# A change to a kernel

A Trainium2 kernel in raw Bass. Each change is traced through the code before it is run; then its result is given, and at the end why.

## The inputs

The reference program's inputs, by name, type and shape:

~~~text
L0_attn_x: float32 [4, 1024, 256]
L0_attn_w_qkv: float32 [768, 256]
L0_attn_w_proj: float32 [256, 256]
L0_attn_b_proj: float32 [256]
L0_attn_q_gamma: float32 [16]
L0_attn_q_beta: float32 [16]
L0_attn_k_gamma: float32 [16]
L0_attn_k_beta: float32 [16]
L0_ffn_w_gate: int32 [768, 256]
L0_ffn_w_up: int32 [768, 256]
L0_ffn_w_down: int32 [256, 768]
L1_attn_w_qkv: float32 [256, 768]
L1_attn_w_out: float32 [256, 256]
L1_attn_head_scales: float32 [8]
L1_ffn_norm_weight: float32 [256]
L1_ffn_router_weight: float32 [16, 256]
L1_ffn_router_bias: float32 [16]
L1_ffn_fc1_weight: float32 [12, 1024, 256]
L1_ffn_fc1_bias: float32 [12, 1024]
L1_ffn_fc2_weight: float32 [12, 256, 1024]
L1_ffn_fc2_bias: float32 [12, 256]
L1_ffn_constant_vectors: float32 [2, 256]
~~~

## The kernel

This version passes the check below. Parts that the changes do not touch are left out, as marked.

~~~python
from contextlib import ExitStack
import numpy as np
import concourse.bass as bass
from concourse import mybir
F32 = mybir.dt.float32
BF16 = mybir.dt.bfloat16
I32 = mybir.dt.int32
U32 = mybir.dt.uint32
ALU = mybir.AluOpType
ACT = mybir.ActivationFunctionType
AX = mybir.AxisListType
P = 128
BATCH, SEQ, DIM = 4, 1024, 256
TOKENS = BATCH * SEQ
TILES = TOKENS // P
TPB = SEQ // P
CD = DIM // P
BLK = 512
TPK = BLK // P
BLOCKS = TOKENS // BLK
# ... lines 21 to 23 left out
E, CAP = 16, 512
SLOT_COLS = 256 + 4
H0, D0 = 16, 16
G0 = 4
HG0 = H0 // G0
QK0_EPS = 1e-6
VS0 = 32
QK_COLS = 2 * H0 * D0
# ... lines 32 to 38 left out
C_IDENT, C_MASK_Q, C_MASK_K, C_BEFORE, C_COS, C_SIN, C_IOTA, C_DIRS, C_NAMES, C_SPARE = np.cumsum(
# ... lines 40 to 48 left out
    half = D0 // 2
# ... lines 50 to 53 left out
    for at, table in ((C_COS, cos), (C_SIN, sin)):
# ... lines 55 to 63 left out
class Alloc:
# ... lines 65 to 73 left out
    def sem(self, name):
        self.sems.append(self.nc.alloc_semaphore(f"{self.phase}_{name}"))
# ... lines 76 to 81 left out
        self.nc, self.phase, self.end = nc, phase, nc.sbuf_usable_end // 32 * 32
# ... lines 83 to 85 left out
def phase_qkv0(nc, d, keep, stacks, shared):
    with ExitStack() as ctx:
        a = Alloc(nc, ctx, "a")
        const = keep["const"]
        ident = const[:, C_IDENT:C_IDENT + P]
# ... lines 91 to 111 left out
        QK = [a.ps(f"QK{i}", [P, QK_COLS]) for i in range(2)]
        V = a.ps("V", [P, DIM])
        YT = [a.ps(f"YT{i}", [P, QK_BLK, P]) for i in range(2)]
# ... lines 115 to 125 left out
        yt_ready, hi_done, lo_done = (a.sem(n) for n in ("yt_ready", "hi_done", "lo_done"))
# ... lines 127 to 133 left out
        def _(sp):
# ... lines 135 to 140 left out
            def store(b, h, pieces=1):
                for k in range(pieces):
                    sp.wait_ge(lo_done, b * TPB + h * TPK + (k + 1) * TPK // pieces)
# ... lines 144 to 172 left out
        def _(pool):
# ... lines 174 to 195 left out
        def _(pe):
            pe.wait_ge(centred, 1)
            def qk(b, t):
# ... lines 199 to 204 left out
                for c in range(CD):
                    mm = pe.matmul(QK[t % 2][:], xT[:, h, c, at:at + P], wT[:, c, 0:QK_COLS],
                                   start=(c == 0), stop=(c == CD - 1))
                mm.then_inc(qk_ready, 1)
            def values(b, t):
                n = b * TPB + t
                h, at = t // TPK, (t % TPK) * P
                if not (first(b) and t < 1):
                    pe.wait_ge(v_done, n)
                for c in range(CD):
                    mm = pe.matmul(V[:], xT[:, h, c, at:at + P], wT[:, c, QK_COLS:3 * DIM],
                                   start=(c == 0), stop=(c == CD - 1))
                mm.then_inc(v_ready, 1)
            def turn(b, t):
                n = b * TPB + t
                pe.wait_ge(y_done, n + 1)
                if not (first(b) and t < 2):
                    pe.wait_ge(lo_done, n - 1)
                for i in range(QK_BLK):
                    mm = pe.matmul(YT[t % 2][:, i], y[:, t % 4, i * P:(i + 1) * P], ident, is_transpose=True,
                                   start=(i == 0), stop=(i == QK_BLK - 1), skip_group_check=True)
                mm.then_inc(yt_ready, 1)
# ... lines 227 to 248 left out
        def _(act):
            for h in range(2):
                act.sem_inc(parts_out[h], 16)
# ... lines 252 to 254 left out
            act.activation(neg[:], ident, ACT.Copy, scale=-1.0).then_inc(neg_set, 1)
            act.wait_ge(vaug_set, 1)
            def steps(b, lo, hi):
                for k in range(lo, hi):
# ... lines 259 to 267 left out
                    if old:
# ... lines 269 to 271 left out
                        act.activation(at[:, 0], YT[t % 2][:], ACT.Copy).then_inc(hi_done, 1)
                        act.wait_ge(turned_low, n - 2)
                        act.activation(at[:, 1], YT[t % 2][:], ACT.Copy).then_inc(lo_done, 1)
                    if k < TPB:
# ... lines 276 to 281 left out
                        act.activation(vaug[:, k % 4, :, 0:D0], V[:].rearrange("p (h c) -> p h c", h=H0),
                                       ACT.Copy).then_inc(v_done, 1)
# ... lines 284 to 290 left out
        def _(dve):
# ... lines 292 to 379 left out
        self.outT = nc.alloc_sbuf_tensor_at("x_outT", [P, SEQ // BLK, BLK], F32, offset=top - 4 * 1024)
# ... lines 381 to 415 left out
class Stacks0:
# ... lines 417 to 422 left out
    def add(self, a, buffers):
        for i in buffers:
            self.q.append(self.shared.q0 if i == 0 else a.sb(f"qst{i}", [P, PAIRS0, SEQ], F32R))
            self.k.append(self.shared.k0 if i == 0 else a.sb(f"kst{i}", [P, PAIRS0, SEQ], F32R))
            self.v.append(self.shared.v0[i] if i < 2 else a.sb(f"vst{i}", [P, TPB, G0, VS0]))
            self.qk_in.append(a.sem(f"q_in{i}"))
            self.v_in.append(a.sem(f"v_in{i}"))
    def load(self, sp, d, b, hg, what="qkv"):
# ... lines 431 to 439 left out
        if "v" in what:
            src = d["v0"][tok, hg * G0 * VS0:(hg + 1) * G0 * VS0].rearrange("(t p) c -> p t c", p=P)
            sp.dma_start(self.v[hg][:].rearrange("p t j c -> p t (j c)"), src).then_inc(self.v_in[hg], 16)
def phase_attention0(nc, d, keep, weights, stacks, shared):
    HALVES = SEQ // BLK
    ROUNDS = HALVES * TPB
    UNITS = ROUNDS * G0
    TPH = TPB // HALVES
    HALF_STEPS = PAIRS0 * TPH * R0
    ORDER = [0, 2, 1, 3]
    STEPS = HALVES * HALF_STEPS
    GROUPS = BATCH * HG0
# ... lines 452 to 457 stand in the diff
    K = len(PAIRS1) * D0
    KM = K + HALVES1
    BUFS = HG0
    MROWS = R0 * PAIRS0 * HALVES1 * TPH
    ROW_DMAS = 16 * R0 * PAIRS0
    ONES_DMAS = 16 * BUFS * R0
    ZERO_ROWS = 4
    def place(s):
        return s + sum(s >= first for first in TURN_UNITS)
    def bank(s):
        return place(s) % SBANKS
# ... lines 469 to 475 stand in the diff
        return g == GROUPS - 1 and s >= WIDE_FROM
    def head_of(g, s):
        return s % G0 if g == GROUPS - 1 and s // G0 > WIDE_FROM // G0 else ORDER[s % G0]
    def exps_before(at):
        return sum(place(s) < at for s in range(UNITS)) - sum(place(s) - LAPS >= at for s in range(UNITS))
    def step_at(x):
        return x // HALF_STEPS, x // (R0 * PAIRS0) % TPH, x // R0 % PAIRS0, R0 - 1 - x % R0
    with ExitStack() as ctx:
        a = Alloc(nc, ctx, "b", stacks.alloc)
        stacks.add(a, range(stacks.EARLY, BUFS))
        qst, kst, vst, q_in, v_in = stacks.q, stacks.k, stacks.v, stacks.qk_in, stacks.v_in
        ident = keep["const"][:, C_IDENT:C_IDENT + P]
        probs = a.sb("probs", [P, RING, BLK])
        outT = shared.outT
        maxima = a.sb("maxima", [P, HALVES, R0 * PAIRS0, TPH])
        mhalves = a.sb("mhalves", [P, P // MROWS, R0 * PAIRS0, HALVES1, TPH])
        mrows = a.sb("mrows", [HALVES * MROWS, P])
        ones = a.sb("ones", [HALVES1, 1, SEQ])
        zero = a.sb("zero", [P, ZERO_ROWS * SLOT_COLS])
        PM = [a.ps(f"PM{i}", [P, HALVES, BLK]) for i in range(MTILES)]
        PS = [a.ps(f"PS{i}", [P, BLK]) for i in range(SBANKS)]
        PO = a.ps("PO", [P, BLK])
        PT = PS[TURN_PLACES[0] % SBANKS][:, 0:P]
        WIDE = [*(tile[:, kh] for tile in PM for kh in range(HALVES)),
                *(PS[b][:] for b in (bank(WIDE_FROM - 2), bank(WIDE_FROM - 1), TURN_PLACES[0] % SBANKS))]
        def score_bank(g, s):
            return WIDE[(s - WIDE_FROM) % WBANKS] if wide(g, s) else PS[bank(s)][:]
# ... lines 503 to 506 left out
        scores, exped, pv_done, out_copied = (a.sem(n) for n in ("scores", "exped", "pv_done", "out_copied"))
        out_stored = [a.sem(f"out_stored{i}") for i in range(HALVES)]
        zeroed, zero_out = a.sem("zeroed"), a.sem("zero_out")
        FIRST_TOKENS, MORE_TOKENS = slice(0, SEQ), slice(SEQ, (BATCH - 1) * SEQ)
# ... lines 511 to 518 left out
        def _(sp):
            def rows(u):
                g, half = u // HALVES, u % HALVES
                sp.wait_ge(m_copied, u + 1)
                for r in range(R0):
                    for p in range(PAIRS0):
                        at, first_row = r * ROWS0 + K, half * MROWS + (r * PAIRS0 + p) * HALVES1 * TPH
                        sp.dma_start(qst[g % BUFS][at:at + HALVES1, p, half * BLK:(half + 1) * BLK].bitcast(F32),
                                     mrows[first_row:first_row + HALVES1 * TPH, :]).then_inc(rows_in, 16)
            def store(g, half):
                b, hg = g // HG0, g % HG0
                sp.wait_ge(out_copied, g * HALVES + half + 2)
                last = (g, half) == (GROUPS - 1, HALVES - 1)
                sp.dma_start(d["att0"][hg, :, b * SEQ + half * BLK:b * SEQ + (half + 1) * BLK], outT[:, half])\
                  .then_inc(shared.last_stored if last else out_stored[half], 16)
            sp.wait_ge(shared.qkv_stored, shared.QKV_DMAS)
            stacks.load(sp, d, 0, 1)
            rows(0)
            for g in range(GROUPS):
                if g > 0:
                    store(g - 1, 1)
                rows(HALVES * g + 1)
# ... lines 541 to 551 stand in the diff
                store(g, 0)
                if g + 1 < GROUPS:
                    rows(HALVES * (g + 1))
                if g == 0:
                    stacks.load(sp, d, 0, 3)
                if g == HG0:
                    for half in range(HALVES):
# ... lines 559 to 563 left out
                if g == GROUPS - 3:
                    sp.wait_ge(zero_out, 16 * ZERO_DMAS)
                    for half in range(HALVES):
# ... lines 567 to 572 left out
            for half in range(HALVES):
# ... lines 574 to 576 left out
        def _(pool):
# ... lines 578 to 581 left out
            for i in range(BUFS):
# ... lines 583 to 587 left out
            def cut_maxima(u):
                half = u % HALVES
# ... lines 590 to 598 left out
            for u in range(TURNS):
# ... lines 600 to 619 left out
                if u == TURNS - 2:
                    pool.wait_ge(shared.bproj_in, 16)
                    for n in range(2):
                        pool.wait_ge(shared.xin_in[n], 16)
                        pool.tensor_tensor(shared.xin[:, n], shared.xin[:, n],
                                           shared.bproj[:].unsqueeze(1).to_broadcast([P, TPK, DIM]), ALU.add)\
                            .then_inc(shared.biased, 1)
            assert (TURNS - FIRST_BLANKS) * BLANKS >= ZERO_DMAS
            pool.wait_ge(zero_out, 16 * ZERO_DMAS)
# ... lines 629 to 635 stand in the diff
                n, buf, first = g * STEPS + x, g % BUFS, half * BLK + t * P
                at = slice(r * ROWS0, r * ROWS0 + K)
                if kh == 0:
                    pe.wait_ge(max_taken, n + 1)
                mm = pe.matmul(PM[n % MTILES][:, kh], qst[buf][at, p, first:first + P],
                               kst[buf][at, p, kh * BLK:(kh + 1) * BLK], start=True, stop=True)
                if kh == HALVES - 1:
                    mm.then_inc(max_scores, 1)
            def max_products(g, x):
                if x == 0:
                    pe.wait_ge(q_in[g % BUFS], (g // BUFS + 1) * turns)
                for kh in range(HALVES):
                    max_product(g, x, kh)
# ... lines 649 to 664 stand in the diff
                if s == 0:
                    pe.wait_ge(v_in[g % BUFS], (g // BUFS + 1) * 16)
                if s % (UNITS // HALVES) == 0:
                    pe.wait_ge(rows_in, (HALVES * g + half + 1) * ROW_DMAS)
                p, r = head_of(g, s) // R0, head_of(g, s) % R0
                free, w = place(s) - SBANKS, s - WIDE_FROM
                if wide(g, s):
                    if w < MTILES * HALVES:
                        pe.wait_ge(max_taken, MTILES + TURNS * HALF_STEPS)
                    elif w == WBANKS - 1:
                        pe.wait_ge(m_copied, TURNS)
                    else:
                        pe.wait_ge(exped, g * UNITS + s - WBANKS + (w < WBANKS) + 1 + SBANKS)
                elif free == TURN_PLACES[0]:
                    pe.wait_ge(m_copied, HALVES * g + 2)
                elif free == TURN_PLACES[1] and g + 1 < GROUPS:
                    pe.wait_ge(m_copied, HALVES * g + 3)
                else:
                    pe.wait_ge(exped, g * UNITS + exps_before(free + 1) + SBANKS)
                at = slice(r * ROWS0, r * ROWS0 + KM)
                pe.matmul(score_bank(g, s), kst[g % BUFS][at, p, kt * P:(kt + 1) * P],
                          qst[g % BUFS][at, p, half * BLK:(half + 1) * BLK], start=True, stop=True).then_inc(scores, 1)
                x = AHEAD + s // HALVES
                ahead, x = g + x // STEPS, x % STEPS
                if ahead < GROUPS:
# ... lines 690 to 707 stand in the diff
            for x in range(HALF_STEPS + LEAD, AHEAD):
                max_products(0, x)
# ... lines 710 to 723 stand in the diff
            act.sem_inc(out_copied, 1)
            for half in range(HALVES):
                act.sem_inc(out_stored[half], 16)
            def copy_rows(u):
                mine = slice(u % HALVES * MROWS, (u % HALVES + 1) * MROWS)
                act.wait_ge(m_turned, u + 1)
                if u >= HALVES:
# ... lines 731 to 743 stand in the diff
                for s in range(UNITS):
# ... lines 745 to 753 stand in the diff
        def _(dve):
            dve.sem_inc(max_taken, MTILES)
            def take(n):
                half, t, p, r = step_at(n % STEPS)
                if n % HALF_STEPS == 0 and n // HALF_STEPS >= HALVES:
                    dve.wait_ge(m_cut, n // HALF_STEPS - 1)
                dve.wait_ge(max_scores, n + 1)
                dve.tensor_reduce(maxima[:, half, r * PAIRS0 + p, t:t + 1], PM[n % MTILES][:].rearrange("p h n -> p (h n)"),
                                  AX.X, ALU.max).then_inc(max_taken, 1)
            for n in range(TURNS * HALF_STEPS):
# ... lines 764 to 787 left out
HPS = SEQ // BLK
def lagged(b, h, lag):
    m = h - lag
    if m >= HPS or (first(b) and m < 0):
        return None
    return b * HPS + m, m % 2, first(b)
# ... lines 794 to 867 left out
def phase_ffn0(nc, d, keep, weights, shared):
    with ExitStack() as ctx:
        a = Alloc(nc, ctx, "c", weights.alloc)
        const = keep["const"]
        ident = const[:, C_IDENT:C_IDENT + P]
# ... lines 873 to 876 left out
        LATE_TOKENS = slice((BATCH - 1) * SEQ, TOKENS)
# ... lines 878 to 881 left out
        x1 = a.sb("x1", [P, 2, TPK, DIM])
        x1T = a.sb("x1T", [P, HALVES1, CD, BLK], F32R)
# ... lines 884 to 895 left out
        TR = [a.ps(f"TR{i}", [P, BLK]) for i in range(2)]
        PG = [a.ps(f"PG{i}", [P, BLK]) for i in range(2)]
        PU = [a.ps(f"PU{i}", [P, BLK]) for i in range(2)]
        PO = [a.ps(f"PO{i}", [P, BLK]) for i in range(2)]
        QK = [PG[0], PG[1], PU[0], PU[1]]
        prep, vset = a.sem("prep"), a.sem("vset")
        seen = a.sem("seen")
        names = ("weighed", "att2_high", "att2_low", "projected", "summed1",
                 "stat1", "aggr1", "std1", "rstd1", "x1_done", "x1_turned", "x1_high", "x1_low", "gated", "upped", "silu", "hidden", "h_high", "h_low",
                 "downed", "summed2", "stat2", "aggr2", "std2", "rstd2", "x2_done", "x2_turned", "x2_high", "x2_low",
                 "qk_ready", "hi_done", "lo_done", "v_ready", "v_copied")
        S = {n: a.sem(n) for n in names}
        x2_out = [a.sem(f"x2_out{i}") for i in range(2)]
        halves_out = a.sem("halves_out")
# ... lines 910 to 915 stand in the diff
            def step(b, h):
                if now := lagged(b, h, 0):
                    n, i, new = now
                    if n == 0:
                        sp.wait_ge(shared.last_stored, 16)
                        sp.dma_start(totals[:], shared.totals_of(d, LATE_TOKENS)).then_inc(totals_in, 16)
# ... lines 922 to 924 left out
                    if n == BLOCKS - HPS:
                        sp.wait_ge(shares_out, 16)
                    if not new:
# ... lines 928 to 931 left out
                if (b, h) == (BATCH - 1, HPS):
# ... lines 933 to 935 left out
                    sp.wait_ge(S["weighed"], BLOCKS)
                    load_keys1(sp, d, 0, shared.q1, shared.k1, shared.q1_in)
                    sp.wait_ge(S["summed1"], BLOCKS * TPK)
                    load_values1(sp, d, 0, shared.v1[0], shared.v1_in)
                if now := lagged(b, h, 2):
                    n, i, new = now
                    tok = slice(n * BLK, (n + 1) * BLK)
                    sp.wait_ge(S["x2_done"], (n + 1) * TPK)
                    sp.dma_start(d["x2"][tok, :].rearrange("(p t) c -> p (t c)", p=P), x2[:, i].rearrange("p t c -> p (t c)"))\
                      .then_inc(x2_out[i] if n < BLOCKS - 1 else shared.ffn_stored, 16)
            block_pipeline(sp, step, LAG)
            for k in range(4):
                sp.wait_ge(S["lo_done"], BLOCKS * 4 + k + 1)
# ... lines 949 to 953 left out
            sp.wait_ge(halves_out, 16 * BLOCKS)
        @block.gpsimd
        def _(pool):
# ... lines 957 to 964 left out
            def step(b, h):
                if (now := lagged(b, h, 0)) and not now[2]:
                    n, i, new = now
# ... lines 968 to 970 left out
                if now := lagged(b, h, 1):
                    n, i, new = now
# ... lines 973 to 978 left out
        def _(pe):
            def turn(out, src, count):
                for c in range(CD):
                    for t in range(TPK):
                        mm = pe.transpose(out[c][:, t * P:(t + 1) * P], src[:, t, c * P:(c + 1) * P], ident)
                    mm.then_inc(count, 1)
            def product(out, lhs, rhs, chunks):
                for k, (left, right) in enumerate(PAIRS1):
                    for c in range(chunks):
                        mm = pe.matmul(out, lhs(left, c), rhs(right, c), start=(k == 0 and c == 0),
                                       stop=(k == len(PAIRS1) - 1 and c == chunks - 1))
                return mm
# ... lines 991 to 996 stand in the diff
                    turn(TR, x2[:, i], S["x2_turned"])
            def turn_x1(b, h):
                if now := lagged(b, h, 0):
                    n, i, new = now
                    pe.wait_ge(S["x1_done"], (n + 1) * TPK)
                    if lagged(b, h, 2):
                        pe.wait_ge(S["lo_done"], n * 4)
                    turn(PG, x1[:, i], S["x1_turned"])
            def step(b, h):
                now = lagged(b, h, 1)
                if now:
                    n, i, new = now
                    pe.wait_ge(S["x1_low"], (n + 1) * CD)
                    if not (new and i == 0):
                        pe.wait_ge(S["lo_done"], n * 4)
                for k in range(HC):
                    if k == 3:
                        turn_x2(b, h)
                    if now:
                        if not (new and i == 0 and k < 2):
                            pe.wait_ge(S["hidden"], n * HC + k - 1)
                        for w, out, done in ((wgate, PG, "gated"), (wup, PU, "upped")):
                            product(out[k % 2][:], lambda s, c: w[:, s, c, k * P:(k + 1) * P], lambda s, c: x1T[:, s, c, :],
                                    CD).then_inc(S[done], 1)
                if now := lagged(b, h, 0):
                    n, i, new = now
                    pe.wait_ge(S["att2_low"], (n + 1) * CD)
                    for t in range(TPK):
# ... lines 1025 to 1028 left out
                        product(PO[t % 2][:, 0:DIM], lambda s, c: att2T[:, s, c, t * P:(t + 1) * P],
                                lambda s, c: wproj[:, s, c, :], CD).then_inc(S["projected"], 1)
                if now := lagged(b, h, 2):
                    n, i, new = now
                    pe.wait_ge(S["x2_low"], (n + 1) * CD)
                    pe.wait_ge(S["hidden"], (n + 2) * HC if lagged(b, h, 1) else BLOCKS * HC)
# ... lines 1035 to 1049 left out
                for t in range(TPK):
                    if t == TPK // 2:
                        turn_x1(b, h)
                    if now:
                        n, i, new = now
# ... lines 1055 to 1065 left out
        def _(act):
            for i in range(2):
                act.sem_inc(v_out[i], 16)
            act.sem_inc(halves_out, 16)
            act.wait_ge(prep, 1)
            act.activation(warm[:], eps[:], ACT.Sqrt)
            def deviation(which, i, n, count, done):
                act.wait_ge(S[count], (n + 1) * TPK)
                act.activation(std[:, which], moments[:, which, :, 1], ACT.Sqrt, bias=eps[:, 0:1]).then_inc(S[done], 1)
            def high_halves(n, xT, banks, name):
                for c in range(CD):
                    act.wait_ge(S[name + "_turned"], n * CD + c + 1)
                    act.activation(xT[:, 0, c], banks[c][:], ACT.Copy).then_inc(S[name + "_high"], 1)
            def step(b, h):
                gated = lagged(b, h, 1)
                for k in range(HC):
                    if k == 3 and (now := lagged(b, h, 2)):
                        high_halves(now[0], x2T, TR, "x2")
                    if k == 2 and (now := lagged(b, h, 0)) and now[0] > 0:
                        n, i, new = now
                        act.wait_ge(S["weighed"], n + 1)
                        act.wait_ge(S["projected"], n * TPK)
                        for c in range(CD):
                            act.activation(att2T[:, 0, c], att[:, c], ACT.Copy).then_inc(S["att2_high"], 1)
                    if gated:
                        n, i, new = gated
                        act.wait_ge(S["gated"], n * HC + k + 1)
                        if not (new and i == 0 and k < 2):
                            act.wait_ge(S["hidden"], n * HC + k - 1)
                        act.activation(gate[:, k % 2], PG[k % 2][:], ACT.Silu).then_inc(S["silu"], 1)
                if now := lagged(b, h, 2):
                    n, i, new = now
                    act.wait_ge(v_out[i], stored(b, h, 2))
                    if n == 0:
                        act.wait_ge(prep, PREP)
                    for t in range(TPK):
                        act.wait_ge(S["v_ready"], n * TPK + t + 1)
                        act.activation(vaug[:, i, :, t, :, 0:D1],
                                       PO[t % 2][:, 0:DIM].rearrange("p (g j c) -> p g j c", g=HG1, j=G1),
                                       ACT.Copy).then_inc(S["v_copied"], 1)
# ... lines 1106 to 1115 stand in the diff
                    act.wait_ge(S["v_copied"], (n + 1) * TPK)
                    act.dma_start(values1(d, n // HPS)[:, :, i].rearrange("g p c -> p g c"),
                                  vaug[:, i].rearrange("p g t j c -> p g (t j c)"))\
                       .then_inc(v_out[i] if n < BLOCKS - 1 else shared.ffn_stored, 16)
                    if n < BLOCKS - 1:
# ... lines 1121 to 1126 stand in the diff
            for i in range(2):
                dve.sem_inc(x2_out[i], 16)
            dve.sem_inc(S["lo_done"], 4)
            dve.sem_inc(S["weighed"], 1)
            dve.sem_inc(S["att2_high"], CD)
            dve.sem_inc(S["att2_low"], CD)
            def moments_of(which, src, n, count, done):
# ... lines 1134 to 1137 left out
                dve.sem_inc(seen, 1)
# ... lines 1139 to 1152 left out
            def weigh(b, h):
                if (now := lagged(b, h, 0)) and now[0] > 0:
                    n, i, new = now
# ... lines 1156 to 1160 left out
            def step(b, h):
                gated = lagged(b, h, 1)
                for k in range(HC):
                    if k == 0:
                        weigh(b, h)
                    if k == 3 and (now := lagged(b, h, 2)):
# ... lines 1167 to 1169 left out
                    if gated:
                        n, i, new = gated
# ... lines 1172 to 1178 left out
                if now := lagged(b, h, 0):
                    n, i, new = now
                    dve.wait_ge(shared.biased, n + 1)
                    for t in range(TPK):
                        dve.wait_ge(S["projected"], n * TPK + t + 1)
                        dve.tensor_tensor(s1[:, t], xin[:, i, t], PO[t % 2][:, 0:DIM], ALU.add).then_inc(S["summed1"], 1)
                    moments_of(0, s1[:], n, "summed1", "1")
                if now := lagged(b, h, 2):
                    n, i, new = now
                    dve.wait_ge(halves_out, n * 16 + 16)
                    for k in range(4):
# ... lines 1190 to 1192 left out
                        dve.tensor_tensor(halves[:, 1, k], QK[k][:], halves[:, 0, k], ALU.subtract)\
                           .then_inc(S["lo_done"], 1)
                if now := lagged(b, h, 0):
                    n, i, new = now
                    norm(0, s1[:], x1[:, i], n, "1", "x1_done")
                now = lagged(b, h, 1)
                for t in range(TPK):
                    if t == TPK // 2 and (other := lagged(b, h, 0)):
                        low_halves(other[0], x1T, [bank[:] for bank in PG], "x1")
                    if now:
                        n, i, new = now
                        dve.wait_ge(S["downed"], n * TPK + t + 1)
                        dve.tensor_tensor(s2[:, t], x1[:, i, t], PO[t % 2][:, 0:DIM], ALU.add).then_inc(S["summed2"], 1)
                if now:
                    moments_of(1, s2[:], now[0], "summed2", "2")
                if now := lagged(b, h, 1):
                    n, i, new = now
# ... lines 1210 to 1232 left out
class Routed:
    def __init__(self, nc, ctx, shared):
# ... lines 1235 to 1237 left out
        self.sums_in = [a.sem(f"sums_in{n}") for n in range(BLOCKS)]
# ... lines 1239 to 1244 left out
class Routing:
    UNITS = [(0, TPB), (TPB, TPB), (2 * TPB, TPB), (3 * TPB, TPK), (3 * TPB + TPK, TPK)]
    ORIGINS = [48, 96, 144, 185]
    STEPS = 20
# ... lines 1249 to 1256 left out
    SEND_COPY = 24
# ... lines 1258 to 1260 left out
    SCATTER = 47
    BEHIND = SCATTER - SEND_COPY
# ... lines 1263 to 1285 left out
        self.before = a.sb("before", [P, P], BF16)
# ... lines 1287 to 1332 left out
        first, count = cls.UNITS[u]
# ... lines 1334 to 1384 left out
    def send_sums(self, sp, outT, g, half):
# ... lines 1386 to 1388 left out
        for j in range(G1):
            rows = slice(j * P // G1, (j + 1) * P // G1)
            sp.dma_start(self.totals[rows, half], outT[j * VS1 + D1:j * VS1 + D1 + 1, half]).then_inc(self.totals_in[half], 16)
# ... lines 1392 to 1421 left out
    def wait_shares_free(self, sp, b):
        sp.wait_ge(self.logits_ready, self.parts_through(b if b + 1 < BATCH else len(self.UNITS) - 1))
# ... lines 1424 to 1426 left out
    def multiply(self, pe, ident, spare, u, k):
# ... lines 1428 to 1430 left out
        if n is not None:
# ... lines 1432 to 1437 left out
            for t in range(TPK):
                for c in range(CD):
                    mm = pe.matmul(out[:, t // 2, t % 2 * DIM:(t % 2 + 1) * DIM],
                                   self.sums[b % 2][:, n % HPS, c, t * P:(t + 1) * P],
                                   self.wout[:, c, :], start=(c == 0), stop=(c == CD - 1))
            mm.then_inc(self.projected, 1)
        n = self.block_at(u, k, self.TURN)
        if n is not None:
# ... lines 1446 to 1449 left out
            for c in range(CD):
                for t in range(TPK):
                    mm = pe.transpose(out[:, c, t * P:(t + 1) * P], self.tokens.x3[:, n * TPK + t, c * P:(c + 1) * P], ident)
            mm.then_inc(self.x3_turned, 1)
        if part := self.part_at(u, k):
# ... lines 1455 to 1460 left out
            for t in part[1]:
                i, at = (start + t) // TPK % HPS, (start + t) % TPK * P
                for c in range(CD):
                    mm = pe.matmul(out[:, 0, t * E:(t + 1) * E], self.x3T[b % 2][:, i, c, at:at + P],
                                   self.wrn[:, c, :], start=(c == 0), stop=(c == CD - 1))
            mm.then_inc(self.logits_ready, 1)
# ... lines 1467 to 1502 left out
    def choose(self, dve, u, k):
# ... lines 1504 to 1520 left out
        for i, first in enumerate(self.STATS[:len(self.blocks(u))]):
# ... lines 1522 to 1535 left out
        if n is not None:
            dve.wait_ge(self.stat, (n + 1) * TPK)
            dve.sem_inc(self.seen, 1)
# ... lines 1539 to 1585 left out
        if k == self.EXPS + 1:
# ... lines 1587 to 1593 left out
            dve.sem_inc(self.seen, 1)
        for tile in self.tiles_at(u, k, self.CHOICE + 5):
            t = tile % TPB
            best = dve.max(self.best[:, t], self.prob[:, t])
            if tile == start + count - 1:
                best.then_inc(step, 1)
                past(7)
                dve.sem_inc(self.seen, 1)
# ... lines 1602 to 1673 left out
    def send(self, pool, d, u, k):
        start, count = self.UNITS[u]
        if self.SCATTER <= k < self.SCATTER + count * TOP_K:
            t, c = (start + (k - self.SCATTER) // TOP_K) % TPB, (k - self.SCATTER) % TOP_K
            if k == self.SCATTER:
                pool.wait_ge(self.routed, u + 1)
                pool.wait_ge(self.xn_done, start + count)
                pool.sem_inc(self.pool_seen, 1)
# ... lines 1682 to 1703 left out
def experts(nc, ctx, d, keep, weights, tokens, shared, banks):
    ST = CAP // P
    PLAIN = E_MLP - E_COPY
    TR, PH, PY = banks
    WARM = (50, 8)
    a, over = Alloc(nc, ctx, "f", shared.alloc), Overlay(nc, "f")
    ident = keep["const"][:, C_IDENT:C_IDENT + P]
# ... lines 1711 to 1769 left out
    def sync(sp):
# ... lines 1771 to 1802 left out
        sp.wait_ge(out_done, 16 * BLOCKS)
        sp.wait_ge(last_out, 16 * ST)
    def tensor(pe):
        def turn(s, i):
            n = s * 2 + i
            pe.wait_ge(x_in[i], (s + 1) * 16)
            for c in range(CD):
                if not is_first(s, i):
                    pe.wait_ge(x_low, (n - 1) * CD + c + 1)
                for t in range(ST):
                    mm = pe.transpose(TR[c][:, t * P:(t + 1) * P], x[:, i, t, c * P:(c + 1) * P], ident)
                mm.then_inc(turned, 1)
        def up(s, i):
# ... lines 1816 to 1818 left out
            for f in range(FC):
# ... lines 1820 to 1822 left out
                for k, (w, half) in enumerate(((w1_high, 0), (w1_high, 1), (w1_low, 0))):
                    for c in range(CD):
                        mm = pe.matmul(PH[f % 4][:], w[:, c, at], xT[:, half, c, :], start=(k == 0 and c == 0),
                                       stop=(k == 2 and c == CD - 1))
                mm.then_inc(h_ready, 1)
        def down(n, i, new):
            pe.wait_ge(w2_done, n + 1)
            for t in range(ST):
# ... lines 1831 to 1833 left out
                for f in range(FC):
                    if t == 0:
                        pe.wait_ge(h_left, n * FC + f + 1)
                    for k, (hidden, w) in enumerate(((h_high, w2_high), (h_low, w2_high), (h_high, w2_low))):
                        mm = pe.matmul(PY[t % 2][:], hidden[:, f, at], w[:, i, f, :], start=(f == 0 and k == 0),
                                       stop=(f == FC - 1 and k == 2))
                mm.then_inc(y_ready, 1)
# ... lines 1841 to 1855 left out
    def scalar(act):
# ... lines 1857 to 1864 left out
        def scale(n, i):
            for t in range(ST):
                act.wait_ge(y_done, n * ST + t + 1)
                act.activation(y[:, i, t], y[:, i, t], ACT.Copy, scale=coef[:, i, t:t + 1]).then_inc(y_scaled, 1)
                if isinstance(n, int) and n == 0:
                    scale_plain(t)
        def body(s, i):
            n = s * 2 + i
            for c in range(CD):
                act.wait_ge(turned, n * CD + c + 1)
                act.activation(xT[:, 0, c], TR[c][:], ACT.Copy).then_inc(x_high, 1)
# ... lines 1876 to 1904 left out
    def gpsimd(pool):
        pool.sem_inc(y_free, 2)
# ... lines 1907 to 1916 left out
        pool.wait_ge(tokens.x3_out, 16 * (BLOCKS - HPS))
        pool.wait_ge(tokens.last_x3_out, 16 * HPS)
        for n in range(LAST):
# ... lines 1920 to 1925 left out
            for t in range(ST):
                pool.wait_ge(y_scaled, n * ST + t + 1)
                pool.sem_inc(pool_seen, 1)
                add(y[:, i, t], to[:, i, t:t + 1])
            pool.wait_ge(sent, 16 * (n + 1) * (ST + 1) + (16 if n > 0 else -16))
            pool.sem_inc(y_free, 1)
# ... lines 1932 to 1949 left out
        pool.wait_ge(out_done, 16 * BLOCKS)
        for t in range(ST):
            pool.wait_ge(last_normed, t + 1)
            pool.sem_inc(pool_seen, 1)
# ... lines 1954 to 2073 left out
def phase_layer1(nc, d, keep, weights, tokens, shared):
    K = len(PAIRS1) * D1
    KM = K + HALVES1
    BUFS = HG1
    GROUPS = BATCH * HG1
    RING = 8
    SBANKS, MTILES = 3, 2
    STEP_LIST = [(qt, kh) for qt in range(TPB) for kh in range(qt // TPK + 1)]
    ROUND_LIST = [(half, kt) for half in range(HPS) for kt in range((half + 1) * TPK)]
    STEPS, ROUNDS = len(STEP_LIST), len(ROUND_LIST)
    UNITS = ROUNDS * G1
# ... lines 2085 to 2120 left out
    with ExitStack() as ctx:
        a = Alloc(nc, ctx, "d", shared.alloc)
        const = keep["const"]
        ident = const[:, C_IDENT:C_IDENT + P]
        qst = [shared.q1] + [a.sb(f"qst{i}", [P, G1, SEQ], F32R) for i in range(1, BUFS)]
        kst = [shared.k1] + [a.sb(f"kst{i}", [P, G1, SEQ], F32R) for i in range(1, BUFS)]
        vst = shared.v1 + [a.sb(f"vst{i}", [P, TPB, G1, VS1]) for i in range(2, BUFS)]
        probs = a.sb("probs", [P, RING, BLK])
        outT = a.sb("outT", [P, HPS, BLK])
# ... lines 2130 to 2135 left out
        PM = [a.ps(f"PM{i}", [P, G1, BLK]) for i in range(MTILES)]
        PS = [a.ps(f"PS{i}", [P, BLK]) for i in range(SBANKS)]
        PO = a.ps("PO", [P, BLK])
        PT = PS[TURN_PLACE % SBANKS][:, 0:P]
        setup, ones_set = a.sem("setup"), a.sem("ones_set")
        q_in = [shared.q1_in] + [a.sem(f"q_in{i}") for i in range(1, BUFS)]
# ... lines 2142 to 2146 left out
        scores, exped, masked, pv_done, out_copied = (
# ... lines 2148 to 2159 left out
        def _(sp):
# ... lines 2161 to 2212 left out
        def _(pe):
            pe.sem_inc(pv_done, RING // G1)
            pe.wait_ge(setup, 2)
            def max_product(g, t, j):
# ... lines 2217 to 2222 left out
                mm = pe.matmul(PM[n % MTILES][:, j, 0:w], qst[g % BUFS][0:K, j, qt * P:(qt + 1) * P],
                               kst[g % BUFS][0:K, j, kh * BLK:kh * BLK + w], start=True, stop=not diagonal)
                if j == G1 - 1:
                    if diagonal:
                        for i in range(G1):
                            mm = pe.matmul(PM[n % MTILES][:, i, w - P:w], identb, mask_q, start=False, stop=True)
# ... lines 2229 to 2232 left out
            def values(g, r):
                half, kt = ROUND_LIST[r]
                q0, w = queries(half, kt)
                if r == 0:
                    pe.wait_ge(v_in[g % BUFS], (g // BUFS + 1) * 16)
                if DIAGONAL[r]:
                    pe.wait_ge(masked, g * MASKS + masks_through(r))
                else:
                    pe.wait_ge(exped, g * UNITS + (r + 1) * G1 + SBANKS)
                if kt == 0:
                    pe.wait_ge(out_copied, g * HPS + half + 1)
                for j in range(G1):
                    mm = pe.matmul(PO[j * VS1:(j + 1) * VS1, q0 - half * BLK:q0 - half * BLK + w],
                                   vst[g % BUFS][:, kt, j, :], probs[:, (r * G1 + j) % RING, 0:w], start=(kt == 0),
                                   stop=(kt == (half + 1) * TPK - 1), tile_position=(0, j * VS1))
                mm.then_inc(pv_done, 1)
            def slot(g, i):
                left = groups_left(g)
                half, kt = ROUND_LIST[i]
# ... lines 2252 to 2297 left out
        def _(pool):
# ... lines 2299 to 2327 left out
        def _(act):
# ... lines 2329 to 2333 left out
            def copy_out(g, half):
                act.wait_ge(pv_done, g * ROUNDS + HALF_ROUNDS[half] + RING // G1)
                if g > 0:
                    act.wait_ge(route.sums_in[half], g * route.SUM_DMAS)
                    act.wait_ge(route.totals_made[half], g)
                act.activation(outT[:, half], PO[:], ACT.Copy).then_inc(out_copied, 1)
# ... lines 2340 to 2364 left out
        def _(dve):
# ... lines 2366 to 2408 left out
def program(nc, d):
# ... lines 2410 to 2413 left out
    with ExitStack() as ctx:
        keep = {"const": ctx.enter_context(nc.sbuf_tensor("const", [P, C_COLS], F32))}
# ... lines 2416 to 2471 left out
~~~

## The check

Each version is built for the chip and then run in the instruction-level simulator with its race detector on. The run must end, and the outputs must be finite and agree with the reference within bounds. A version can fail by a data race, a semaphore race, a deadlock, NaN or inf, wrong values, a read of memory that it has not written, or a refusal by the build. The simulator fills memory that was never written with NaN and refuses most reads of bytes that still belong to an earlier tile.

## Change 1, to the kernel above

~~~diff
--- before.py
+++ after.py
@@ -452,6 +452,9 @@
     TURNS = GROUPS * HALVES
     AHEAD = 24
     TURN_UNITS = [24, 56]
+    BURST, BEHIND = 2, 3
+    VPARTS = G0 // BURST
+    VCOLS = BLK // VPARTS
     LEAD = 3
     RING = 16
     SBANKS, MTILES = 3, 2
@@ -469,7 +472,7 @@
     TURN_PLACES = [place(first) - 1 for first in TURN_UNITS]
     LAPS = UNITS + len(TURN_UNITS)
     assert LAPS % SBANKS == 0 and HALF_STEPS % MTILES == 0 and UNITS % RING == 0
-    assert len({at % SBANKS for at in TURN_PLACES}) == 1 and all(first % G0 == 0 for first in TURN_UNITS)
+    assert len({at % SBANKS for at in TURN_PLACES}) == 1 and all(first % BURST == 0 for first in TURN_UNITS)
     WIDE_FROM = TURN_UNITS[0]
     WBANKS = MTILES * HALVES + SBANKS
     def wide(g, s):
@@ -541,11 +544,11 @@
                 if g == 0:
                     stacks.load(sp, d, 0, 2)
                 if g > 0 and (g - 1) // HG0 + 1 < BATCH:
-                    sp.wait_ge(pv_done, g * ROUNDS + RING // G0)
+                    sp.wait_ge(pv_done, (g * ROUNDS + RING // G0) * VPARTS)
                     stacks.load(sp, d, (g - 1) // HG0 + 1, (g - 1) % HG0)
                 if g == GROUPS - 2:
                     sp.wait_ge(shares_out, 16)
-                    sp.wait_ge(pv_done, g * ROUNDS + RING // G0)
+                    sp.wait_ge(pv_done, (g * ROUNDS + RING // G0) * VPARTS)
                     for n in range(2):
                         shared.load_sums(sp, d, n)
                         shared.load_tokens(sp, d, n)
@@ -629,7 +632,7 @@
             pool.wait_ge(shared.biased, 2)
         @block.tensor
         def _(pe):
-            pe.sem_inc(pv_done, RING // G0)
+            pe.sem_inc(pv_done, RING // G0 * VPARTS)
             turns = 16 * QK_DMAS0
             def max_product(g, x, kh):
                 half, t, p, r = step_at(x)
@@ -649,16 +652,18 @@
             def turn_max(u):
                 pe.wait_ge(m_cut, u + 1)
                 pe.transpose(PT, mhalves[:].rearrange("p n r i m -> p (n r i m)"), ident).then_inc(m_turned, 1)
-            def values(g, R):
+            def values(g, R, first, end):
                 half, kt = R // TPB, R % TPB
-                pe.wait_ge(exped, g * UNITS + (R + 1) * G0 + SBANKS)
-                if kt == 0:
-                    pe.wait_ge(out_copied, g * HALVES + half + 1)
+                cols = slice(first * VCOLS, end * VCOLS)
+                if first == 0:
+                    pe.wait_ge(exped, g * UNITS + (R + 1) * G0 + SBANKS)
+                    if kt == 0:
+                        pe.wait_ge(out_copied, g * HALVES + half + 1)
                 for i in range(G0):
                     j = head_of(g, R * G0 + i)
-                    mm = pe.matmul(PO[j * VS0:(j + 1) * VS0, :], vst[g % BUFS][:, kt, j, :], probs[:, (R * G0 + i) % RING],
-                                   start=(kt == 0), stop=(kt == TPB - 1), tile_position=(0, j * VS0))
-                mm.then_inc(pv_done, 1)
+                    mm = pe.matmul(PO[j * VS0:(j + 1) * VS0, cols], vst[g % BUFS][:, kt, j, :], probs[:, (R * G0 + i) % RING, cols],
+                                   start=(kt == 0 and first == 0), stop=(kt == TPB - 1 and end == VPARTS), tile_position=(0, j * VS0))
+                mm.then_inc(pv_done, end - first)
             def score(g, s):
                 R = s // G0
                 half, kt = R // TPB, R % TPB
@@ -690,18 +695,17 @@
                     if x == 0 and s % HALVES == 0:
                         pe.wait_ge(q_in[ahead % BUFS], (ahead // BUFS + 1) * turns)
                     max_product(ahead, x, s % HALVES)
-            def burst(g, R):
-                for s in range(R * G0, (R + 1) * G0):
+            def burst(g, k):
+                for s in range(k * BURST, (k + 1) * BURST):
                     score(g, s)
                 for i, first in enumerate(TURN_UNITS):
                     u = HALVES * g + 1 + i
-                    if first == (R + 1) * G0 and u < TURNS:
+                    if first == (k + 1) * BURST and u < TURNS:
                         pe.wait_ge(exped, g * UNITS + exps_before(TURN_PLACES[i] - SBANKS + 1) + SBANKS)
                         turn_max(u)
-                if R > 0:
-                    values(g, R - 1)
-                elif g > 0:
-                    values(g - 1, ROUNDS - 1)
+                of, v = (g, k - BEHIND) if k >= BEHIND else (g - 1, k - BEHIND + ROUNDS * VPARTS)
+                if of >= 0:
+                    values(of, v // VPARTS, v % VPARTS, v % VPARTS + 1)
             for x in range(HALF_STEPS + LEAD):
                 max_products(0, x)
             turn_max(0)
@@ -710,14 +714,17 @@
             pe.wait_ge(ones_set, ONES_DMAS)
             pe.wait_ge(m_copied, 1)
             for g in range(GROUPS):
-                for R in range(ROUNDS if g < GROUPS - 1 else WIDE_FROM // G0):
-                    burst(g, R)
-            s = WIDE_FROM
-            for R in range(WIDE_FROM // G0 + 1, ROUNDS + 2):
-                while s < min((R + 1) * G0, UNITS):
+                for k in range((UNITS if g < GROUPS - 1 else WIDE_FROM) // BURST):
+                    burst(g, k)
+            s, v = WIDE_FROM, WIDE_FROM // BURST - BEHIND
+            if v % VPARTS:
+                values(GROUPS - 1, v // VPARTS, v % VPARTS, VPARTS)
+            for R in range(-(-v // VPARTS), ROUNDS):
+                while s < min((R + 3) * G0, UNITS):
                     score(GROUPS - 1, s)
                     s += 1
-                values(GROUPS - 1, R - 2)
+                for part in range(VPARTS):
+                    values(GROUPS - 1, R, part, part + 1)
         @block.scalar
         def _(act):
             act.sem_inc(exped, SBANKS)
@@ -731,13 +738,13 @@
                     act.wait_ge(rows_in, (u + 1 - HALVES) * ROW_DMAS)
                 act.activation(mrows[mine], PT[mine], ACT.Copy).then_inc(m_copied, 1)
             def copy_out(g, half):
-                act.wait_ge(pv_done, g * ROUNDS + (half + 1) * TPB + RING // G0)
+                act.wait_ge(pv_done, (g * ROUNDS + (half + 1) * TPB + RING // G0) * VPARTS)
                 act.wait_ge(out_stored[half], g * 16 + 16)
                 act.activation(outT[:, half], PO[:], ACT.Copy).then_inc(out_copied, 1)
             def unit(g, s):
                 act.wait_ge(scores, g * UNITS + s + 1)
                 if s % G0 == 0:
-                    act.wait_ge(pv_done, g * ROUNDS + s // G0 + 1)
+                    act.wait_ge(pv_done, (g * ROUNDS + s // G0 + 1) * VPARTS)
                 act.activation(probs[:, s % RING], score_bank(g, s), ACT.Exp).then_inc(exped, 1)
             copy_rows(0)
             for g in range(GROUPS):
@@ -745,9 +752,9 @@
                     unit(g, s)
                     if s + 1 in TURN_UNITS and (u := HALVES * g + 1 + TURN_UNITS.index(s + 1)) < TURNS:
                         copy_rows(u)
-                    if s == G0 - 1 and g > 0:
+                    if s == BEHIND * BURST - 1 and g > 0:
                         copy_out(g - 1, 1)
-                    if s == UNITS // HALVES + G0 - 1:
+                    if s == UNITS // HALVES + (BEHIND * BURST if g < GROUPS - 1 else 2 * G0) - 1:
                         copy_out(g, 0)
             copy_out(GROUPS - 1, 1)
         @block.vector
@@ -910,6 +917,7 @@
         v_out = [a.sem(f"v_out{i}") for i in range(2)]
         PREP = 2
         LAG = 2
+        LAST_FILLS = 16
         block = ctx.enter_context(nc.Block())
         @block.sync
         def _(sp):
@@ -991,6 +999,10 @@
             def turn_x2(b, h):
                 if now := lagged(b, h, 2):
                     n, i, new = now
+                    if n == BLOCKS - 1:
+                        pe.wait_ge(S["lo_done"], BLOCKS * 4)
+                        for _ in range(LAST_FILLS):
+                            pe.matmul(PG[0][:, 0:P], ident, ident, start=True, stop=True)
                     pe.wait_ge(S["x2_done"], (n + 1) * TPK)
                     if n > 0:
                         pe.wait_ge(S["x2_low"], n * CD)
@@ -1106,10 +1118,6 @@
                 if now := lagged(b, h, 0):
                     n, i, new = now
                     deviation(0, i, n, "aggr1", "std1")
-                    high_halves(n, x1T, PG, "x1")
-                if now := lagged(b, h, 1):
-                    n, i, new = now
-                    deviation(1, i, n, "aggr2", "std2")
                 if now := lagged(b, h, 2):
                     n, i, new = now
                     tok = slice(n * BLK, (n + 1) * BLK)
@@ -1121,6 +1129,11 @@
                         act.wait_ge(S["lo_done"], (n + 1) * 4 + 4)
                         act.dma_start(d["qk1"][:, :, tok].rearrange("a p n -> p a n"),
                                       halves[:].rearrange("p s k n -> p (s k) n")).then_inc(halves_out, 16)
+                if now := lagged(b, h, 0):
+                    high_halves(now[0], x1T, PG, "x1")
+                if now := lagged(b, h, 1):
+                    n, i, new = now
+                    deviation(1, i, n, "aggr2", "std2")
             block_pipeline(act, step, LAG)
         @block.vector
         def _(dve):
~~~

### Trace

1. The hunks, in order.
- Constants: `BURST, BEHIND = 2, 3`, `VPARTS = 2`, `VCOLS = 256`.
- The assert on `TURN_UNITS` now tests against `BURST`.
- The SP waits on `pv_done` and the PE preset are multiplied by `VPARTS`.
- `values` takes a column range of `PO` and `probs`; its waits and `start` apply to part 0 only; `pv_done` rises by `end - first`.
- `burst` issues two scores and one values part, three bursts behind.
- The main loop and the tail of the last group are re-indexed.
- The ACT waits on `pv_done` are scaled, and the `copy_out` points move.
- FFN: `LAST_FILLS = 16` matmuls into `PG[0][:, 0:P]` in `turn_x2`, after a `lo_done` wait.
- FFN ACT: `high_halves(x1)` and `deviation(1)` move behind the two DMA issues.

2. Numbers. ROUNDS = 16, UNITS = 64, GROUPS = 16, RING = 16, WIDE_FROM = 24, and 32 parts per group. The assert holds: 24 and 56 are even. The `pv_done` preset is 8, and every part adds 1. A group adds 32, which matches the factor 2 in all waits.

3. Accumulation in `PO`. Does part 1 at kt = 0, with `start=False`, add onto the previous half's sums? The Trainium skill, PSUM — Partial Sum Buffer, states that a first matmul clears the written-bits of the whole bank on the quadrants it writes, and that a later matmul without that flag overwrites where the bit is clear. `PO` is [128, 512] fp32, one bank, and head j writes quadrant j, since VS0 = 32. Part 0 at kt = 0 clears all four quadrants and sets columns 0 to 255. Part 1 finds columns 256 to 511 clear and overwrites. For kt = 1 to 7 both parts add. This is the idiom of one first matmul per bank and quadrant with disjoint columns, and the sums come out right. The new matmuls carry no `skip_group_check`; what is checked about groups is not printed.

4. Coverage of parts. Burst k ≥ 3 runs v = k − 3, so 0 to 28. Bursts 0, 1 and 2 of the next group run v = 29, 30 and 31 of group g − 1. In the last group k runs 0 to 11, giving v up to 8, which is R = 4, part 0. Then `v = 12 - 3 = 9` is odd, so `values(15, 4, 1, 2)` follows, and R runs from 5 to 15 with both parts. Every part is issued once. In the tail, R = 5 first scores up to s = 31, and its values need exps through s = 23.

5. Reads of `probs`. Part 0 waits `exped >= g*64 + (R+1)*4 + 3`. Part 1 follows that wait on the PE queue. Part 0 of round R sits in burst 2R + 3, whose scores reach 4R + 7, so scores 4R to 4R + 3 were issued earlier.

6. Overwrite of `probs`. `unit` at s = 4m waits `pv_done >= (16g + m + 1)*2`. Less the preset, that is 2(16g + m − 3) parts, so rounds through m − 4 are complete in both column halves. Round m − 4 owns those four slots. Can this block? Its part 1 is in burst 2m − 4, ahead of score 4m in burst 2m. In the tail, exp of round m needs values m − 4, issued after scores through round m − 2, whose `exped` bank waits name earlier exps only.

7. `copy_out(g, 0)`, g < 15. It follows unit s = 32 + 6 − 1 = 37 and waits `(16g + 12)*2`, which is parts through v = 15, in burst 18 after scores 36 and 37. Those scores reuse banks of units 33 and 34, which ACT handles before. The next writer is v = 16 in burst 19, after scores 38 and 39, which need exps 35 and 36. It waits `out_copied >= 2g + 2` and `exped` through unit 35. With the preset of 1, the copy of (g, 0) brings the count to 2g + 2, so `PO` is read before part 0 writes, and part 1 comes later still.

8. `copy_out(g - 1, 1)`. It follows unit 5 and waits `(16(g-1) + 20)*2`, which is v = 31 of g − 1, in burst 2 after scores 4 and 5. The next writer, v = 0 in burst 3, waits `out_copied >= 2g + 1`. Scores 6 and 7 before it need exps 3 and 4. No cycle forms.

9. Last group. The copy follows s = 32 + 8 − 1 = 39 and needs R = 7, issued after scores through 39. R = 8 first scores 40 to 43. With WBANKS = 7 their wait is `exped >= 960 + s - 7 + 1 + 3`, exps through s − 7, at most 36. Then `values(15, 8, 0, 1)` waits on `out_copied`, which ACT gives after unit 39. ACT's wait at s = 36 needs R = 5, issued long before. The final copy waits (240 + 20)·2 = 520 = 8 + 512.

10. Turns. `first == (k+1)*2` holds at k = 11 and 27, right after scores 23 and 55, as before. The last group includes k = 11, where u = 31 < 32. The SP wait `(16g + 4)*2` means all parts of group g − 1, so the reload of that buffer follows its last read of `vst`, which its scores precede. The reload comes one burst later at most, and burst 2 needs nothing from it.

11. Fill matmuls. `lo_done` has a preset of 4 and gains 4 per block, so `lo_done >= 32` means blocks 0 to 6 are done, and it rises to 36 only with block 7. Block 6 is processed in the step before, on DVE after `QK` products that PE issued before this wait. So the read `QK[0]` = `PG[0]` of block 6 precedes the fills. DVE's high half of `QK` comes before its subtraction, which reads `halves[:, 0, k]`; that wait lies in lines 1190 to 1192, left out. The Silu reads of `PG[0]` for block 7 belong to the previous step, where PE waited `hidden >= (n+2)*HC` with n = 6 before the `QK` products. The `x1` copies of block 7 are covered by the `x1_low` wait of that step. In the final step lags 0 and 1 give None, so nothing reads `PG[0]` until the block 7 `QK` product. That product is a matmul on the same engine, and the PSUM page states that matmuls start and complete in program order. The operands are SBUF `ident` and a PSUM output of 128 columns, both legal.

12. ACT reorder. The moved-up waits are `v_copied`, ACT's own, and `lo_done >= (n+1)*4 + 4`. On DVE the lag-2 `lo_done` block stands before `norm(0, ...)` and `low_halves(x1)`, so it needs neither `x1_high` nor `std2`. It needs `halves_out >= 16n + 16`, issued a step earlier, and, in lines left out, `qk_ready` and its own high halves. On PE the `QK` products precede `turn_x1`, which itself waits `lo_done >= n*4`. `std1` is still produced before the DMAs. No wait is removed: `high_halves` and `deviation` carry theirs.

13. Weighing. No printed line gives a race, a cycle or wrong sums. The riskiest new access is part 1 at kt = 0 without `start`, closed by part 0's `start=(kt == 0 and first == 0)` on the same bank and quadrant. Next come the fills, closed by `pe.wait_ge(S["lo_done"], BLOCKS * 4)`. The remaining doubt is a check on accumulation groups, which is not printed. The forecast is a pass.

Verdict before the run: it passes the check (chance of passing: 77 in 100).

### Result

The version passed the check.

## Why change 1 passed

A near version failed with a data race:

~~~text
PsumBankConflict: PSUM bank conflict (core 0): Activation READ(b_PO) and the earlier PE WRITE(b_PO) both use PSUM bank 7, partitions 0-31, and nothing orders them: the earlier instruction is PE instruction #475 and engine Activation is only synchronized with PE instructions through #470.
Prior Instruction I-2159 :  PE Matmult out=[dt.float32@b_PO_set+256:[[512, 32], [1, 256]]] in=[dt.float32@b_probs_set+6400:[[8192, 128], [1, 256]], dt.float32@x_v00_51_set+896:[[1024, 128], [1, 32]]] start_tensor_calc=False stop_tensor_calc=True tile_size=(128, 32) tile_position=(0, 0) 
[cut]
~~~

From that version to this one (the hunks that bear on the fault; 2 others are left out):

~~~diff
--- before.py
+++ after.py
@@ -658,10 +658,10 @@
                 if first == 0:
                     pe.wait_ge(exped, g * UNITS + (R + 1) * G0 + SBANKS)
-                if kt == 0:
-                    pe.wait_ge(out_copied, (g * HALVES + half) * VPARTS + end)
+                    if kt == 0:
+                        pe.wait_ge(out_copied, g * HALVES + half + 1)
                 for i in range(G0):
                     j = head_of(g, R * G0 + i)
                     mm = pe.matmul(PO[j * VS0:(j + 1) * VS0, cols], vst[g % BUFS][:, kt, j, :], probs[:, (R * G0 + i) % RING, cols],
-                                   start=(kt == 0 and first == 0), stop=(kt == TPB - 1), tile_position=(0, j * VS0))
+                                   start=(kt == 0 and first == 0), stop=(kt == TPB - 1 and end == VPARTS), tile_position=(0, j * VS0))
                 mm.then_inc(pv_done, end - first)
             def score(g, s):
@@ -738,9 +738,8 @@
                     act.wait_ge(rows_in, (u + 1 - HALVES) * ROW_DMAS)
                 act.activation(mrows[mine], PT[mine], ACT.Copy).then_inc(m_copied, 1)
-            def copy_out(g, half, part):
-                act.wait_ge(pv_done, (g * ROUNDS + (half + 1) * TPB + RING // G0 - 1) * VPARTS + part + 1)
+            def copy_out(g, half):
+                act.wait_ge(pv_done, (g * ROUNDS + (half + 1) * TPB + RING // G0) * VPARTS)
                 act.wait_ge(out_stored[half], g * 16 + 16)
-                cols = slice(part * VCOLS, (part + 1) * VCOLS)
-                act.activation(outT[:, half, cols], PO[:, cols], ACT.Copy).then_inc(out_copied, 1)
+                act.activation(outT[:, half], PO[:], ACT.Copy).then_inc(out_copied, 1)
             def unit(g, s):
                 act.wait_ge(scores, g * UNITS + s + 1)
@@ -754,12 +753,9 @@
                     if s + 1 in TURN_UNITS and (u := HALVES * g + 1 + TURN_UNITS.index(s + 1)) < TURNS:
                         copy_rows(u)
-                    for part in range(VPARTS):
-                        at = (part + BEHIND) * BURST - (VPARTS - 1) * BURST - 1
-                        if s == at and g > 0:
-                            copy_out(g - 1, 1, part)
-                        if s == (UNITS // HALVES + at if g < GROUPS - 1 else UNITS // HALVES + 2 * G0 - 1):
-                            copy_out(g, 0, part)
-            for part in range(VPARTS):
-                copy_out(GROUPS - 1, 1, part)
+                    if s == BEHIND * BURST - 1 and g > 0:
+                        copy_out(g - 1, 1)
+                    if s == UNITS // HALVES + (BEHIND * BURST if g < GROUPS - 1 else 2 * G0) - 1:
+                        copy_out(g, 0)
+            copy_out(GROUPS - 1, 1)
         @block.vector
         def _(dve):
~~~

The change splits each values round into two 256-column parts of `PO`, which is still one PSUM bank. The Trainium skill, PSUM — Partial Sum Buffer, states that two engines on one bank and quadrant collide even at disjoint columns, so the guard goes by bank. The passing `copy_out` waits `(g * ROUNDS + (half + 1) * TPB + RING // G0) * VPARTS`. For g = 0, half = 0 that is 24: the preset 8 plus all 16 parts.

The near version copied per part and waited `(... - 1) * VPARTS + part + 1`, which is 23 for part 0. ACT then read columns 0 to 255 with nothing ordering it against part 1 of kt = 7. The message names that write: I-2159, `b_PO_set+256`, 256 columns, `stop_tensor_calc=True`. Its `b_probs_set+6400` is slot 12, column 256, which fits round 7 (28 % 16 = 12). The message is cut before it prints the read, but `copy_out` is the only printed ACT read of `b_PO` and the part-1 copy waits 24, which covers that write, so the read is the part-0 copy.

On the other side, `pe.wait_ge(out_copied, g * HALVES + half + 1)` holds part 0 of the next half until the whole-bank copy is done, and part 1 follows it. Part 1 at kt = 0 overwrites because part 0's `start` cleared the bank's written-bits, as step 3 sets out. Neither version was run on a chip.

The trace in hindsight. Steps 7 to 9 decided it: the `copy_out` waits cover both parts of the last round, and `out_copied` holds the next writer. The trace did not state the bank rule behind those waits, and step 13 ranked part 1 without `start` as the riskiest access, while the near version broke at the ACT read of `PO`. Steps 11 and 12 rested partly on left-out lines, as they said; step 11 also took the placing of the `QK` products from them. The result settles the doubt of steps 3 and 13: the check accepts the split group without `skip_group_check`. It also shows no race or deadlock from the fills or the ACT reorder in the simulator.

To carry over. When matmul output is split into column ranges of one PSUM bank, check that a read by another engine waits for every part written to that bank and quadrant, not only for its own columns, and that the next writer waits for that read.
